# A change to a kernel

A Trainium2 kernel in raw Bass. Each change is traced through the code before it is run; then its result is given, and at the end why.

## The inputs

The reference program's inputs, by name, type and shape:

~~~text
x: float32 [4, 1024, 256]
ctx_1024: float32 [4, 64, 256]
g_xattn: float32 [1]
g_ffn: float32 [1]
L0_xattn_Wq: float32 [256, 256]
L0_xattn_Wk: float32 [256, 256]
L0_xattn_Wv: float32 [256, 256]
L0_xattn_gru_wih: float32 [768, 256]
L0_xattn_gru_whh: float32 [768, 256]
L0_xattn_gru_bih: float32 [768]
L0_xattn_gru_bhh: float32 [768]
L0_xattn_slot_norm_w: float32 [256]
L0_xattn_input_norm_w: float32 [256]
L0_ffn_gate_w: float32 [16, 256]
L0_ffn_up_w: float32 [16, 1024, 256]
L0_ffn_up_b: float32 [16, 1024]
L0_ffn_gw: float32 [16, 1024, 256]
L0_ffn_gb: float32 [16, 1024]
L0_ffn_down_w: float32 [16, 256, 1024]
L0_ffn_down_b: float32 [16, 256]
L0_ffn_sh_gate_w: float32 [512, 256]
L0_ffn_sh_up_w: float32 [512, 256]
L0_ffn_sh_down_w: float32 [256, 512]
~~~

## The kernel

This version passes the check below. Parts that the changes do not touch are left out, as marked.

~~~python
import concourse.bass as bass
from concourse import mybir
from contextlib import ExitStack
F32 = mybir.dt.float32
F32R = mybir.dt.float32r
F16 = mybir.dt.float16
I32 = mybir.dt.int32
U32 = mybir.dt.uint32
ALU = mybir.AluOpType
ACT = mybir.ActivationFunctionType
AX = mybir.AxisListType.X
P = 128
GROUP = 512
BLK = GROUP // P
RSQRT_MAGIC = 0x5F3759DF
class Steps:
    def __init__(self, eng, sem, done=0):
        self.eng, self.sem, self.n = eng, sem, done
    def add(self, ins):
        ins.then_inc(self.sem, 1)
        self.n += 1
    def wait(self):
        self.eng.wait_ge(self.sem, self.n)
    def do(self, ins):
        self.add(ins)
        self.wait()
# ... lines 27 to 33 left out
def flamingo_kernel(nc, x, ctx_tok, tanh_in, wq, wk_t, wv_t, wih_t, whh_t, vectors, gate_t,
                    w_expert, gate_b, up_b, down_b, w_shared, out):
    T, D = x.shape
    M = ctx_tok.shape[0]
    B = 4
    MB = M // B
    KC = D // P
    G = T // GROUP
    PAIRS = B // 2
    GPP = G // PAIRS
# ... lines 44 to 47 left out
    with ExitStack() as whole:
# ... lines 49 to 54 left out
        def sem(name):
            return whole.enter_context(nc.semaphore(name))
# ... lines 57 to 61 left out
        slots = ssb("slots", [P, KC, T])
# ... lines 63 to 123 left out
        with ExitStack() as setup:
# ... lines 125 to 149 left out
            W = 3 * D // 2
# ... lines 151 to 183 left out
            def _(act):
# ... lines 185 to 201 left out
                for k in range(KC):
                    last = nc.scalar.activation(kq_f[:, k, :], bank[:, 0, k * M:(k + 1) * M], ACT.Copy,
                                                scale=scaled_w[:, k:k + 1])
# ... lines 205 to 226 left out
            def _(pool):
# ... lines 228 to 233 left out
                nc.gpsimd.affine_select(out=ident[:, :], in_=ident[:, :], compare_op=ALU.not_equal, fill=1.0,
                                        base=0, pattern=[[-1, P]], channel_multiplier=1).then_inc(c_pool, 1)
# ... lines 236 to 243 left out
                for j in range(GPP):
                    nc.gpsimd.affine_select(out=own_block[:, :, :], in_=own_block[:, :, :], compare_op=ALU.not_equal,
                                            fill=1.0, base=-BLK * j, pattern=[[-1, BLK], [0, P]],
                                            channel_multiplier=1).then_inc(c_pool, 1)
                    n += 1
                    pool.wait_ge(c_pool, n)
                for h in range(2):
                    part = pick_group[:, h, :].rearrange("p (b m) -> p b m", b=2)
                    for sign, base in ((1, -BLK * h), (-1, BLK * h + BLK - 1)):
                        nc.gpsimd.affine_select(out=part, in_=part, compare_op=ALU.is_ge, fill=0.0, base=base,
                                                pattern=[[-sign * 2 * BLK, 2], [0, MB]],
                                                channel_multiplier=sign).then_inc(c_pool, 1)
# ... lines 256 to 258 left out
                nc.gpsimd.tensor_tensor(whh_lo[:, :, :], whh_sb[:, :, :], whh_hi[:, :, :].bitcast(F32),
                                        ALU.subtract).then_inc(p_wlo, 1)
                for b in range(B):
                    lo = (b % 2) * MB
                    pool.wait_ge(a_whi, 2 + b)
                    nc.gpsimd.tensor_tensor(kq_lo[:, :, b, lo:lo + MB], kq_f[:, :, b * MB:(b + 1) * MB],
                                            kq_hi[:, :, b, lo:lo + MB].bitcast(F32), ALU.subtract).then_inc(p_wlo, 1)
# ... lines 266 to 308 left out
            def _(dve):
# ... lines 310 to 318 left out
                nc.vector.tensor_scalar(scaled_w[:, :], vecs[:, 12:14], SCALE, None, ALU.mult).then_inc(v_vec, 1)
# ... lines 320 to 331 left out
                def normalise(g):
                    for t in range(g * BLK, (g + 1) * BLK):
                        nc.vector.tensor_scalar(xs[:, t, :], xs[:, t, :], mv[:, t, 0:1], rstd[:, t:t + 1],
                                                ALU.subtract, ALU.mult).then_inc(n_x, 1)
# ... lines 336 to 342 left out
                for g in range(G1):
                    dve.wait_ge(t_x, g + 1)
                    sl = slice(g * GROUP, (g + 1) * GROUP)
                    nc.vector.tensor_copy(slots[:, :, sl], turn[:, g % 2, :, :]).then_inc(s_s0, 1)
# ... lines 347 to 350 left out
                for b in range(2):
                    dve.wait_ge(a_whi, 1 + B + b + 1)
                    nc.vector.tensor_tensor(vw_lo[rows_of(b), :, :], vw_f[rows_of(b), :, :],
                                            vw_hi[rows_of(b), :, b, :].bitcast(F32), ALU.subtract).then_inc(v_wlo, 1)
                    if b == 0:
                        first_low(dve, G1 - 1)
        with ExitStack() as loop:
# ... lines 358 to 431 left out
            def _(pe):
                def gru_unit(it, pair, g4, c, between=None):
# ... lines 434 to 436 left out
                    half = slice((g4 % 2) * GROUP, (g4 % 2 + 1) * GROUP)
# ... lines 438 to 448 left out
                    def from_attention(out, f, start):
                        cols = slice(f * P, (f + 1) * P)
# ... lines 451 to 480 left out
                def scores(s, pair, split_before):
                    for h in range(2):
                        for part in (s_hi, s_lo):
                            pe.wait_ge(part, split_before + GPP - 1 + h)
# ... lines 485 to 557 left out
            def _(act):
                def gru_unit(it, pair, g4, c, meanwhile=None):
# ... lines 560 to 562 left out
                    nc.scalar.activation(tr[:, c, :], gate_r[:, :], ACT.Tanh, bias=half_b_rz[:, c:c + 1],
                                         scale=0.5).then_inc(a_r, 1)
                    act.wait_ge(m_z, u + 1)
                    nc.scalar.activation(tz[:, c, :], gate_z[:, :], ACT.Tanh, bias=half_b_rz[:, 2 + c:3 + c],
                                         scale=0.5).then_inc(a_z, 1)
                    act.wait_ge(m_h, u + 1)
                    nc.scalar.activation(hb[:, c, :], gate_h[:, :], ACT.Identity, bias=half_b_hn[:, c:c + 1],
                                         scale=0.5).then_inc(a_h, 1)
# ... lines 571 to 574 left out
                def slots_high(it, pair, g4):
                    act.wait_ge(v_new, it * UNITS + (pair * GPP + g4) * 2 + 3)
                    sl = tokens(pair, g4)
                    nc.scalar.activation(slots_hi[:, :, sl], slots[:, :, sl], ACT.Copy).then_inc(s_hi, 1)
                def copy_rms(s, h):
                    act.wait_ge(m_rms, 2 * s + h + 1)
                    nc.scalar.activation(rms_c[:, h, :], rms_b[:, :], ACT.Copy).then_inc(a_rms, 1)
# ... lines 582 to 590 left out
                def attention_hi(s, pair, h):
                    act.wait_ge(v_attn, 2 * s + h + 1)
                    half = slice(h * GROUP, (h + 1) * GROUP)
# ... lines 594 to 628 left out
                for free in (a_r, a_z, a_h):
                    act.sem_inc(free, 1)
# ... lines 631 to 637 left out
                def first_slots(g):
                    sl = slice(g * GROUP, (g + 1) * GROUP)
                    act.wait_ge(t_x, g + 1)
                    nc.scalar.activation(slots[:, :, sl], turn_banks1(g), ACT.Copy).then_inc(s_s0, 1)
# ... lines 642 to 660 left out
            def _(dve):
                def gru_unit(it, pair, g4, c, meanwhile=None):
# ... lines 663 to 666 left out
                    nc.vector.scalar_tensor_tensor(pre[:, :], tr[:, c, :], 1.0, hb[:, c, :], ALU.add,
                                                   ALU.mult).then_inc(v_q, 1)
# ... lines 669 to 674 left out
                    nc.vector.tensor_tensor(dif[:, :], slots[:, c, sl], nn[:, c, :], ALU.subtract).then_inc(v_dif, 1)
                    dve.wait_ge(v_dif, u + 1)
                    dve.wait_ge(a_z, u + 2)
                    nc.vector.scalar_tensor_tensor(dif[:, :], tz[:, c, :], 1.0, dif[:, :], ALU.add,
                                                   ALU.mult).then_inc(v_mix, 1)
# ... lines 680 to 682 left out
                def token_rms(s, pair):
                    dve.wait_ge(s_ss, GPP * (s + 1))
                    cols = slice(pair * GPP * BLK, (pair + 1) * GPP * BLK)
# ... lines 686 to 689 left out
                    def do(ins):
                        n[0] += 1
                        ins.then_inc(v_rms if n[0] < 11 else v_rmsd, 1)
                        if n[0] < 11:
                            dve.wait_ge(v_rms, s * 10 + n[0])
                    rsqrt_steps(nc.vector, do, rms[:, :], ms[:, :], rms_t[:, :])
                    assert n[0] == 11
                def spread_steps(s):
                    dve.wait_ge(m_rmst, s + 1)
                    nc.vector.tensor_tensor(
                        spread[:, :, :], own_block[:, :, :],
                        rms_b[0:GPP * BLK, 0:P].rearrange("p (a q) -> p a q", a=1).to_broadcast([GPP * BLK, BLK, P]),
                        ALU.mult).then_inc(v_diag, 1)
                def scale_scores(s, h):
                    dve.wait_ge(m_score, 2 * s + h + 1)
                    dve.wait_ge(a_rms, 2 * s + h + 1)
                    nc.vector.tensor_tensor(expo[:, h * GROUP:(h + 1) * GROUP], score[:, h, :], rms_c[:, h, :],
                                            ALU.mult).then_inc(v_mul, 1)
                def maximum(s):
                    dve.wait_ge(v_mul, 2 * s + 2)
                    nc.vector.reduce_max(top[:, :], expo[:, :], AX).then_inc(v_top, 1)
                    dve.wait_ge(v_top, s + 1)
                    nc.vector.tensor_scalar(neg_top[:, :], top[:, :], -1.0, None, ALU.mult).then_inc(v_neg, 1)
                def token_sum(s):
# ... lines 714 to 716 left out
                    nc.vector.tensor_scalar(rsum[:, :], half_mask[:, :], rden[:, :], None, ALU.mult).then_inc(v_rsum, 1)
                def half_of(h):
                    return slice(h * GROUP, (h + 1) * GROUP)
                def csum_reciprocal(s, h, part):
                    dve.wait_ge(a_csum, 2 * s + h + 1)
                    cols = slice(part * GROUP // 2, (part + 1) * GROUP // 2)
                    nc.vector.reciprocal(csum_c[:, h, cols], csum_c[:, h, cols]).then_inc(v_rec, 1)
                def attention_half(s, h):
                    dve.wait_ge(v_rec, 4 * s + 2 * h + 2)
                    nc.vector.scalar_tensor_tensor(expo[:, half_of(h)], expo[:, half_of(h)], rden[:, :], csum_c[:, h, :],
                                                   ALU.mult, ALU.mult).then_inc(v_attn, 1)
# ... lines 728 to 735 left out
                def half_iteration(it, pair, softmax):
                    s = 2 * it + pair + 1
                    def last_low():
                        attention_lo(s - 1, pair, 1)
# ... lines 740 to 782 left out
                nc.vector.scalar_tensor_tensor(shift1[:, :], mv1[:, :, 0], -1.0, rstd1[:, :], ALU.mult,
                                               ALU.mult).then_inc(v_sh1, 1)
# ... lines 785 to 791 left out
                for g in range(G1, G):
                    sl = slice(g * GROUP, (g + 1) * GROUP)
                    dve.wait_ge(s_s0, g + 1)
                    if g < G - 1:
                        nc.vector.tensor_copy(slots_hi[:, :, sl], slots[:, :, sl]).then_inc(s_hi, 1)
# ... lines 797 to 803 left out
            def _(pool):
                def multiply(g):
                    sl = slice(g * GROUP, (g + 1) * GROUP)
                    nc.gpsimd.tensor_tensor(square[:, g % 2, :, :], slots[:, :, sl], slots[:, :, sl],
                                            ALU.mult).then_inc(s_sqk, 1)
# ... lines 809 to 814 left out
                with pool.Fori(0, ITERS - 1) as it:
                    for g in range(G):
# ... lines 817 to 824 left out
                        nc.gpsimd.tensor_tensor(slots_lo[:, :, sl], slots[:, :, sl], slots_hi[:, :, sl].bitcast(F32),
                                                ALU.subtract).then_inc(s_lo, 1)
        attention.close()
        E = gate_t.shape[1]
        CAP = -(-T // E) * 2
        WCOL = 6 * P
        FS = w_shared.shape[1]
        FE = w_expert.shape[2]
        HALF_F = FE // 2
        LAG = 2
        G_BIS = G // 2
        ROW = D + E
        BIG = 8192.0
# ... lines 838 to 844 stand in the diff
        hrows = rows[:, 0:D].rearrange("(g b p) d -> g p b d", b=BLK, p=P)
        def right(name, shape, dt=F32):
            return whole.enter_context(nc.sbuf_tensor(name, shape, dt, side="right"))
        raw = right("raw", [P, FE, WCOL])
        idx_all = right("idx_all", [P, E, BLK], U32)
        idx_in = right("idx_in", [P, BLK], U32)
        got = right("got", [P, BLK, ROW])
# ... lines 852 to 854 left out
        with ExitStack() as dense:
            lsb, lps = tensors(dense)
            sg = lsb("sg", [P, GROUP])
            thr = lsb("thr", [P, 1], I32)
            same_e = lsb("same_e", [P, P])
            before = lsb("before", [P, P])
            work = lsb("work", [P, 8, GROUP])
# ... lines 862 to 871 left out
            hid = lsb("hid", [P, 2, GROUP])
            hid_hi = lsb("hid_hi", [P, FS, GROUP], F32R)
            hid_lo = lsb("hid_lo", [P, FS, GROUP], F32R)
# ... lines 875 to 880 left out
            bit = lsb("bit", [P, 1], I32)
            cand = lsb("cand", [P, 1], I32)
            keep = lsb("keep", [P, 1], I32)
            cnt = lsb("cnt", [P, 1])
            score_t = lsb("score_t", [P, GROUP])
            tots = lsb("tots", [P, 4])
# ... lines 887 to 894 stand in the diff
            wide = lps("wide", [P, 4, 512])
            down = lps("down", [P, 2, 512])
            logit = lps("logit", [P, 512])
            small = lps("small", [P, 512])
            above = work[:, 0, :]
            tie = work[:, 1, :]
            count = work[:, 2, :]
            taken = work[:, 3, :]
            slot = work[:, 4, :]
            ones = work[:, 5, :]
            slot_i = work[:, 6, :].bitcast(I32)
# ... lines 906 to 918 stand in the diff
            p2 = sem("p2")
            t_tok, t_h = sem("t_tok"), sem("t_h")
            v2 = sem("v2")
            v_x1, v_st, v_ln, a_norm, v_norm = (sem(n) for n in ("v_x1", "v_st", "v_ln", "a_norm", "v_norm"))
            a_hf, a_hh, h_lo = sem("a_hf"), sem("a_hh"), sem("h_lo")
            v_gw, p_sh, a_sh = sem("v_gw"), sem("p_sh"), sem("a_sh")
            m_log, a_sg, t_score, a_score, w_score = (sem(n) for n in ("m_log", "a_sg", "t_score", "a_score", "w_score"))
            m_g, m_u, a_silu, v_hid, a_hid, p_lo = (sem(n) for n in ("m_g", "m_u", "a_silu", "v_hid", "a_hid", "p_lo"))
# ... lines 927 to 933 stand in the diff
            @block.sync
            def _(sp):
                def load_x(g):
                    if g >= 4:
# ... lines 938 to 948 left out
                sp.dma_start(raw[:, 0:FS, :], w_shared).then_inc(l_sh, 16)
# ... lines 950 to 955 left out
                sp.dma_start(raw[:, 0:HALF_F, :], w_expert[0, :, 0:HALF_F, :]).then_inc(l_w[0], 16)
                sp.wait_ge(a_score, 1)
                srows = rows[:, D:ROW].rearrange("(g c p) e -> c p g e", c=BLK, p=P)
                for c in range(BLK):
                    sp.dma_start(srows[c], score_t[:, c * P:(c + 1) * P].rearrange("p (g e) -> p g e", e=E))\
                        .then_inc(w_score, 16)
                def store_y(g):
# ... lines 963 to 978 stand in the diff
                    sp.wait_ge(w_rows[i], 16 * G // 2)
            def plus_x1(engine, g):
                yv = y[:, :, :].rearrange("p b (k q) -> p k b q", k=KC)
                x1 = slots[:, :, bass.ds(g * GROUP, GROUP)].rearrange("p k (b q) -> p k b q", q=P)
                engine.tensor_tensor(yv, yv, x1, ALU.add).then_inc(p_y, 1)
            @block.gpsimd
            def _(pool):
                def iota_select(dst, src, op, fill, base):
                    nc.gpsimd.affine_select(out=dst[:, :], in_=src[:, :], compare_op=op, fill=fill, base=base,
                                            pattern=[[1, P]], channel_multiplier=-1).then_inc(p2, 1)
                nc.gpsimd.memset(gw_hi[:, :, :].bitcast(F32), 0.0).then_inc(p2, 1)
                nc.gpsimd.memset(gw_lo[:, :, :].bitcast(F32), 0.0).then_inc(p2, 1)
                nc.gpsimd.memset(same_e[:, :], 0.0).then_inc(p2, 1)
                for n in range(1 - G, G):
                    pool.wait_ge(p2, 3 + n + G - 1)
# ... lines 994 to 1004 stand in the diff
                        f = g - 2
                        pool.wait_ge(a_sh, 1)
                        nc.gpsimd.tensor_tensor(sh_lo[:, f, :], raw[:, f, :], sh_hi[:, f, :].bitcast(F32),
                                                ALU.subtract).then_inc(p_sh, 1)
                    sl = slice(g * GROUP, (g + 1) * GROUP)
                    pool.wait_ge(a_hf, g + 1)
                    pool.wait_ge(a_hh, g + 1)
                    nc.gpsimd.tensor_tensor(slots_lo[:, :, sl], h_f[g % 2][:, :, :],
                                            slots_hi[:, :, sl].bitcast(F32), ALU.subtract).then_inc(h_lo, 1)
                def hidden_lo(n, f):
                    pool.wait_ge(a_hid, n + 3)
                    nc.gpsimd.tensor_tensor(hid_lo[:, f % FS, :], hid[:, f % 2, :], hid_hi[:, f % FS, :].bitcast(F32),
                                            ALU.subtract).then_inc(p_lo, 1)
                def add_x1(g):
                    pool.wait_ge(a_y, g + 2)
                    plus_x1(nc.gpsimd, g)
                pool.sem_inc(p_lo, 2)
                for f in range(LAG):
                    hidden_lo(f, f)
                with pool.Fori(0, G - 1) as g:
# ... lines 1025 to 1032 stand in the diff
                    pool.wait_ge(w_rows[i], 16 * G // 2)
                nc.gpsimd.tensor_copy(idx_in[:, :], idx_all[:, 0, :]).then_inc(p_idx, 1)
                pool.wait_ge(p_idx, 1)
                for j in range(BLK):
                    pool.indirect_dma_start(got[:, j, :], None, rows,
# ... lines 1038 to 1042 left out
            def count_mm():
                return nc.tensor.matmul(small[:, 0:1], same_e[:, :], cnt[:, :], start=True, stop=True)
            @block.tensor
            def _(pe):
                def turn_slots(g):
                    if g >= 2:
                        pe.wait_ge(v_x1, g - 1)
                    for b in range(BLK):
                        for k in range(KC):
                            c0 = g * GROUP + b * P
# ... lines 1053 to 1069 left out
                def router(g):
                    pe.wait_ge(h_lo, g + 1)
                    sl = slice(g * GROUP, (g + 1) * GROUP)
                    c0 = P - E - g * E
# ... lines 1074 to 1080 left out
                def into_hidden(n, g, f, between=None):
                    sl = bass.ds(g * GROUP, GROUP)
                    for bank, s_m, s_v, c in ((f % 2, m_g, a_silu, 0), (2 + f % 2, m_u, v_hid, 2)):
                        pe.wait_ge(s_v, n + 1)
                        m = 0
                        for k in range(KC):
                            if c == 2 and k == 1 and between is not None:
                                between()
                            cols = slice((c + k) * P, (c + k + 1) * P)
                            for w, h in ((sh_hi, slots_hi), (sh_hi, slots_lo), (sh_lo, slots_hi)):
                                m += 1
                                last = nc.tensor.matmul(wide[:, bank, :], w[:, f, cols], h[:, k, sl],
                                                        start=(m == 1), stop=(m == 3 * KC))
                        last.then_inc(s_m, 1)
                def out_of_hidden(n, g, f):
                    pe.wait_ge(p_lo, n + 3)
                    if f == 0:
                        pe.wait_ge(a_y, g + 1)
                    for b in range(BLK):
                        tok = slice(b * P, (b + 1) * P)
                        for m, (h, w) in enumerate(((hid_hi, sh_hi), (hid_lo, sh_hi), (hid_hi, sh_lo))):
                            last = nc.tensor.matmul(down[:, b // 2, (b % 2) * D:(b % 2 + 1) * D], h[:, f, tok],
                                                    w[:, f, 4 * P:6 * P], start=(f == 0 and m == 0 and b % 2 == 0),
                                                    stop=(f == FS - 1 and m == 2), skip_group_check=True)
                    last.then_inc(m_dn, 1)
                def body(g, f, between=None):
                    n = g * FS + f
                    into_hidden(n + LAG, g + (f + LAG) // FS, (f + LAG) % FS, between)
                    out_of_hidden(n, g, f)
# ... lines 1110 to 1126 left out
                pe.wait_ge(p2, 3 + 2 * G)
# ... lines 1128 to 1141 left out
                body(G_BIS, 0)
                pe.wait_ge(v_tot, 1)
                nc.tensor.matmul(small[:, 1:2], same_e[:, :], tots[:, 0:1], start=True, stop=True)
                nc.tensor.matmul(small[:, 2:3], before[:, :], tots[:, 1:2], start=True, stop=True).then_inc(m_tot, 1)
                body(G_BIS, 1)
                pe.wait_ge(v_tot, 2)
                nc.tensor.matmul(small[:, 3:4], before[:, :], tots[:, 2:3], start=True, stop=True).then_inc(m_tot, 1)
                body(G_BIS, 2)
                pe.wait_ge(v_slot, 1)
                pe.wait_ge(a_score, 1)
                for c in range(BLK):
# ... lines 1153 to 1170 stand in the diff
            @block.scalar
            def _(act):
                def normalise(g):
                    act.wait_ge(v_ln, g // 2 + 1)
                    if g >= 2:
                        act.wait_ge(w_rows[g % 2], 16 * (g // 2))
                        act.wait_ge(t_h, g - 1)
                    for b in range(BLK):
                        c0 = g * GROUP + b * P
                        i, j = g // 2 % 2, g % 2 * BLK + b
                        last = nc.scalar.activation(hg[:, g % 2, b, :].rearrange("p (k q) -> p k q", k=KC), slots[:, :, c0:c0 + P], ACT.Identity,
                                                    bias=shift2[:, i, j:j + 1], scale=rstd2[:, i, j:j + 1])
                    last.then_inc(a_norm, 1)
                def copy_h(g):
                    act.wait_ge(t_h, g + 1)
                    sl = slice(g * GROUP, (g + 1) * GROUP)
                    if g < G - 2:
                        if g >= 2:
                            act.wait_ge(h_lo, g - 1)
                        nc.scalar.activation(h_f[g % 2][:, :, :], h_banks(g)[:, :, :], ACT.Copy).then_inc(a_hf, 1)
                    nc.scalar.activation(slots_hi[:, :, sl], h_banks(g)[:, :, :], ACT.Copy).then_inc(a_hh, 1)
                def hidden(n, f):
                    act.wait_ge(m_g, n + 1)
                    act.wait_ge(v_hid, n + 1)
                    nc.scalar.activation(silu[:, f % 2, :], wide[:, f % 2, :], ACT.Silu).then_inc(a_silu, 1)
                    act.wait_ge(v_hid, n + 3)
                    act.wait_ge(m_dn, n + 1)
                    nc.scalar.activation(hid_hi[:, f % FS, :], hid[:, f % 2, :], ACT.Copy).then_inc(a_hid, 1)
                def scale_sums(g):
                    act.wait_ge(m_dn, (g + 2) * FS)
                    act.wait_ge(w_y, 16 * g + 1)
# ... lines 1202 to 1212 stand in the diff
                act.wait_ge(l_sh, 16)
                nc.scalar.activation(sh_hi[:, :, :], raw[:, 0:FS, :], ACT.Copy).then_inc(a_sh, 1)
                copy_h(1)
                for g in range(2, G, 2):
# ... lines 1217 to 1222 left out
                act.sem_inc(a_hid, 2)
# ... lines 1224 to 1226 left out
                nc.scalar.activation(sg[:, :], logit[:, :], ACT.Sigmoid).then_inc(a_sg, 1)
                nc.scalar.preload_act_table(ACT.Silu)
                hidden(0, 0)
                act.wait_ge(t_score, 1)
                nc.scalar.activation(score_t[:, :], logit[:, :], ACT.Copy).then_inc(a_score, 1)
                hidden(1, 1)
                with act.Fori(0, G_BIS + 1) as g:
# ... lines 1234 to 1244 stand in the diff
                scale_sums(G - 1)
            @block.vector
            def _(dve):
                st = Steps(dve, v2)
                def add_x(g):
                    sl = slice(g * GROUP, (g + 1) * GROUP)
                    dve.wait_ge(t_tok, g + 1)
                    dve.wait_ge(l_xg[g % 4], 16 * (g // 4 + 1))
                    for k in range(KC):
                        last = nc.vector.scalar_tensor_tensor(
                            slots[:, k, sl].rearrange("p (b q) -> p b q", q=P),
                            turn_banks(g)[:, k, :].rearrange("p (b q) -> p b q", q=P), tanh_g[:, 0:1],
                            x_of(g)[:, :, k * P:(k + 1) * P], ALU.mult, ALU.add)
                    last.then_inc(v_x1, 1)
                def statistics(g, b):
                    if b == 0:
                        dve.wait_ge(v_x1, g + 1)
                    c0 = g * GROUP + b * P
                    nc.vector.bn_stats(stats2[:, g % 2 * BLK + b, :], slots[:, :, c0:c0 + P]).then_inc(v_st, 1)
                def chain(q):
# ... lines 1265 to 1270 left out
                    def do(ins):
                        st.add(ins)
                        st.wait()
                    do(nc.vector.tensor_scalar(var2[:, :], mv2[:, :, 1], LN_EPS, None, ALU.add))
                    rsqrt_steps(nc.vector, do, rstd2[:, q % 2, :], var2[:, :], rtmp2[:, :])
                    nc.vector.scalar_tensor_tensor(shift2[:, q % 2, :], mv2[:, :, 0], -1.0, rstd2[:, q % 2, :], ALU.mult,
                                                   ALU.mult).then_inc(v_ln, 1)
                    dve.wait_ge(v_ln, q + 1)
                for q in range(G // 2):
# ... lines 1280 to 1285 left out
                    if q == 0:
                        dve.wait_ge(l_gw, 16)
                        dve.wait_ge(p2, 2)
                        nc.vector.tensor_copy(gw_hi[:, :, P - E:P], gw_f[:, :, :]).then_inc(v_gw, 1)
                        dve.wait_ge(v_gw, 1)
                        nc.vector.tensor_tensor(gw_lo[:, :, P - E:P], gw_f[:, :, :], gw_hi[:, :, P - E:P].bitcast(F32),
                                                ALU.subtract).then_inc(v_gw, 1)
                for g in (G - 2, G - 1):
                    dve.wait_ge(w_rows[g % 2], 16 * (g // 2))
                    dve.wait_ge(t_h, g - 1)
                    for b in range(BLK):
                        c0 = g * GROUP + b * P
                        i, j = g // 2 % 2, g % 2 * BLK + b
                        last = nc.vector.tensor_scalar(
                            hg[:, g % 2, b, :].rearrange("p (k q) -> p k q", k=KC), slots[:, :, c0:c0 + P],
                            rstd2[:, i, j:j + 1], shift2[:, i, j:j + 1], ALU.mult, ALU.add)
                    last.then_inc(v_norm, 1)
                dve.wait_ge(h_lo, G - 2)
                for g in (G - 2, G - 1):
                    sl = slice(g * GROUP, (g + 1) * GROUP)
                    dve.wait_ge(a_hh, g + 1)
                    nc.vector.tensor_tensor(slots_lo[:, :, sl], h_banks(g)[:, :, :], slots_hi[:, :, sl].bitcast(F32),
                                            ALU.subtract).then_inc(h_lo, 1)
                for i in range(2):
                    dve.wait_ge(w_rows[i], 16 * G // 2)
                dve.wait_ge(t_h, G)
                st.add(nc.vector.memset(ones[:, :], 1.0))
# ... lines 1313 to 1318 stand in the diff
                    dve.wait_ge(v_bis, 3 * u + 1)
                    nc.vector.tensor_scalar(slot[:, :], sg[:, :], cand[:, 0:1].bitcast(F32), 0.0, ALU.is_ge, ALU.add,
                                            accum_out=cnt[:, :]).then_inc(v_cnt, 1)
                def bisect_keep(u):
                    dve.wait_ge(m_cnt, u + 1)
                    nc.vector.tensor_scalar(keep[:, :], small[:, 0:1], float(CAP), -1.0, ALU.is_ge,
                                            ALU.mult).then_inc(v_bis, 1)
                    dve.wait_ge(v_bis, 3 * u + 2)
                    nc.vector.scalar_tensor_tensor(thr[:, :], keep[:, :], bit[:, 0:1], thr[:, :], ALU.bitwise_and,
# ... lines 1328 to 1331 left out
                def hidden(n, f):
                    dve.wait_ge(m_u, n + 1)
                    dve.wait_ge(a_silu, n + 3)
                    dve.wait_ge(a_hid, n + 1)
                    dve.wait_ge(p_lo, n + 1)
                    nc.vector.tensor_tensor(hid[:, f % 2, :], silu[:, f % 2, :], wide[:, 2 + f % 2, :],
                                            ALU.mult).then_inc(v_hid, 1)
# ... lines 1339 to 1364 left out
                st.do(nc.vector.tensor_copy(tots[:, 2:3], count[:, GROUP - 1:GROUP]))
                dve.sem_inc(v_tot, 1)
                hidden(n + 1, 1)
                dve.wait_ge(m_tot, 2)
                st.do(nc.vector.tensor_scalar(offs[:, 2:3], small[:, 3:4], -1.0 - BIG, None, ALU.add))
                st.do(nc.vector.scalar_tensor_tensor(slot[:, :], count[:, :], offs[:, 2:3], taken[:, :], ALU.add,
                                                     ALU.mult))
                nc.vector.tensor_scalar(slot[:, :], slot[:, :], BIG, None, ALU.add).then_inc(v_slot, 1)
                hidden(n + 2, 2)
                dve.wait_ge(t_slot, 1)
                st.do(nc.vector.tensor_copy(slot_i[:, :], logit[:, :]))
                st.add(nc.vector.tensor_scalar(hi_i[:, :], slot_i[:, :], 4, None, ALU.logical_shift_right))
                st.do(nc.vector.tensor_scalar(lo_i[:, :], slot_i[:, :], BW - 1, None, ALU.bitwise_and))
# ... lines 1378 to 1404 stand in the diff
        RING = 4
        AHEAD = 5
        with ExitStack() as experts:
            lsb, lps = tensors(experts)
            w_hi = lsb("w_hi", [P, FE, WCOL], F32R)
            w_lo = lsb("w_lo", [P, FE, WCOL], F32R)
            b_gate = lsb("b_gate", [P, E, FE])
            b_up = lsb("b_up", [P, E, FE])
            b_down = lsb("b_down", [P, E, D])
# ... lines 1414 to 1431 left out
            k_g, k_u, k_silu, k_hid, k_hi, k_lo, k_dn = (sem(f"k_{n}") for n in ("g", "u", "silu", "hid", "hi", "lo", "dn"))
# ... lines 1433 to 1437 left out
            def _(sp):
# ... lines 1439 to 1442 left out
                with sp.Fori(0, E - 1) as e:
                    for h in range(2):
                        sp.wait_ge(a_w, e * FE + (h + 1) * HALF_F)
                        sp.wait_ge(v_w, e * FE + (h + 1) * HALF_F)
# ... lines 1447 to 1485 left out
            def _(pe):
# ... lines 1487 to 1493 left out
                def into_hidden(e, f):
# ... lines 1495 to 1497 left out
                    for bank, free, done, c in ((egate, k_silu, k_g, 0), (eup, k_hid, k_u, 2)):
                        pe.wait_ge(free, n + 1)
# ... lines 1500 to 1506 left out
                def out_of_hidden(e, f):
                    n = e * FE + f
                    pe.wait_ge(k_lo, n + 1)
                    if f == 0:
                        pe.wait_ge(k_out, BLK * e + 1)
                    for j in range(BLK):
                        tok = slice(j * P, (j + 1) * P)
                        for m, (h, w) in enumerate(((eh_hi, w_hi), (eh_lo, w_hi), (eh_hi, w_lo))):
                            last = nc.tensor.matmul(edown[:, j // 2, (j % 2) * D:(j % 2 + 1) * D], h[:, f % RING, tok],
                                                    w[:, f, 4 * P:6 * P], start=(f == 0 and m == 0 and j % 2 == 0),
                                                    stop=(f == FE - 1 and m == 2), skip_group_check=True)
                    last.then_inc(k_dn, 1)
# ... lines 1519 to 1529 left out
                pe.sem_inc(k_dn, FE)
# ... lines 1531 to 1535 left out
            def _(act):
                def split(e, f):
                    if f % HALF_F == 0:
                        act.wait_ge(l_w[f // HALF_F], 16 * (e + 1))
                    act.wait_ge(k_dn, e * FE + f + 1)
                    nc.scalar.activation(w_hi[:, f, :], raw[:, f, :], ACT.Copy).then_inc(a_w, 1)
                def rows_hi(e):
                    act.wait_ge(t_xt, e + 1)
                    nc.scalar.activation(xt_hi[:, :, :], exps[:, :, :], ACT.Copy).then_inc(a_xt, 1)
                def expert(e, more):
                    for f in range(FE):
# ... lines 1547 to 1557 left out
                        act.wait_ge(k_dn, n + 1 + FE - RING)
                        nc.scalar.activation(eh_hi[:, f % RING, :], ehid[:, f % 2, :], ACT.Copy).then_inc(k_hi, 1)
# ... lines 1560 to 1573 left out
            def _(dve):
                def split(e, f):
                    dve.wait_ge(a_w, e * FE + f + 1)
                    nc.vector.tensor_tensor(w_lo[:, f, :], raw[:, f, :], w_hi[:, f, :].bitcast(F32),
                                            ALU.subtract).then_inc(v_w, 1)
                def rows_lo(e):
                    dve.wait_ge(a_xt, e + 1)
                    nc.vector.tensor_tensor(xt_lo[:, :, :], exps[:, :, :], xt_hi[:, :, :].bitcast(F32),
                                            ALU.subtract).then_inc(v_xt, 1)
                def take_scores(e, first=False):
                    if not first:
                        dve.wait_ge(k_yo, e)
                    nc.vector.tensor_scalar(weight[:, :, :], got[:, :, bass.ds(D + e, 1)], tanh_g[:, 1:2], None,
                                            ALU.mult).then_inc(v_wt, 1)
                def results(e, more):
# ... lines 1589 to 1592 left out
                    def scale(j):
                        return nc.vector.tensor_scalar(yo[:, j, :], yo[:, j, :], weight[:, j, :], None, ALU.mult)
                    dve.wait_ge(k_dn, (e + 2) * FE)
# ... lines 1596 to 1604 left out
                    else:
                        add_bias(0)
                        for j in range(BLK):
# ... lines 1608 to 1610 left out
                            scale(j).then_inc(k_yo, 1)
                def expert(e, more):
                    for f in range(FE):
# ... lines 1614 to 1617 left out
                        nc.vector.scalar_tensor_tensor(
                            ehid[:, f % 2, :], eup[:, f % 2, :], b_up[:, bass.ds(e, 1), f:f + 1].rearrange("p a b -> p (a b)"),
                            esilu[:, f % 2, :], ALU.add, ALU.mult).then_inc(k_hid, 1)
# ... lines 1621 to 1625 left out
                        nc.vector.tensor_tensor(eh_lo[:, f % RING, :], ehid[:, f % 2, :],
                                                eh_hi[:, f % RING, :].bitcast(F32), ALU.subtract).then_inc(k_lo, 1)
# ... lines 1628 to 1693 left out
~~~

## The check

Each version is built for the chip and then run in the instruction-level simulator with its race detector on. The run must end, and the outputs must be finite and agree with the reference within bounds. A version can fail by a data race, a semaphore race, a deadlock, NaN or inf, wrong values, a read of memory that it has not written, or a refusal by the build. The simulator fills memory that was never written with NaN and refuses most reads of bytes that still belong to an earlier tile. The race detector takes semaphore waits and drains, with what follows from them, as order. Queue order serves between TensorE's matmuls and transposes, except in the row-tile case below; on another engine it does not order a compute instruction's write after an earlier compute instruction's read, whatever the distance. It also counts as data races, when nothing orders them, two engines on one PSUM bank and 32-partition quadrant, reads included; two matmuls from different row tiles of one tiling mode into one bank and quadrant; and two Pool instructions in which different Q7 cores both read or both write the same 16 partitions, the cores being counted from each operand's start partition. A wait on an engine's compute instruction covers its earlier compute instructions. Most reads of SBUF or PSUM bytes last written under another tensor's name are refused, padding included.

## Change 1, to the kernel above

~~~diff
--- before.py
+++ after.py
@@ -838,7 +838,9 @@
         HALF_T = T // 2
         AW, BW = 32, 16
         W = BLK * G
-        HOT = W // (2 * FS)
+        HALVES = 2
+        HW = W // HALVES
+        HC = HW * E
         assert G * E == P and CAP == AW * BW and 2 * FS * G_BIS >= 30 and E % BLK == 0 and FS == BLK == 4
         rows = nc.dram_tensor("token_rows", (T, ROW), F32, kind="Internal").ap()
         ids = nc.dram_tensor("token_ids", (E, CAP), U32, kind="Internal").ap()
@@ -887,8 +889,11 @@
             offs = lsb("offs", [P, 4])
             hi_f = lsb("hi_f", [P, GROUP], F16)
             lo_f = lsb("lo_f", [P, GROUP], F16)
-            iota_i = lsb("iota_i", [P, AW], I32)
-            iota_f = lsb("iota_f", [P, AW], F16)
+            tok_h = lsb("tok_h", [P, W, E], F16)
+            part_i = lsb("part_i", [P, 1], I32)
+            part_f = lsb("part_f", [P, 1])
+            four_i = lsb("four_i", [P, BW, BLK], I32)
+            own_e = lsb("own_e", [P, BW, BLK])
             tok_i = lsb("tok_i", [P, W], I32)
             tok_f = lsb("tok_f", [P, W])
             ids_sb = lsb("ids_sb", [P, E // BLK, BW], U32)
@@ -906,13 +911,20 @@
             hi_i = work[:, 7, :].bitcast(I32)
             lo_i = work[:, 0, :].bitcast(I32)
             h_f = (silu, hid)
-            hot_b = work[:, :, :].rearrange("p a b -> p (a b)").bitcast(F16).rearrange("p (w e b) -> p w (e b)", e=E, b=BW)
-            HOT_F = HOT * E * AW // 2
-            free = [got[:, :, :].rearrange("p b c -> p (b c)")]
-            free += [raw[:, HALF_F:FE, :].rearrange("p f c -> p (f c)")[:, i * HOT_F:] for i in range(3)]
-            free += [slots[:, k, i * HOT_F:] for k in range(KC) for i in range(G_BIS * GROUP // HOT_F)]
-            hot_a = [part[:, 0:HOT_F].bitcast(F16).rearrange("p (w e a) -> p w (e a)", e=E, a=AW) for part in free]
-            assert len(hot_a) * HOT == W
+            flat_raw = raw[:, HALF_F:FE, :].rearrange("p f c -> p (f c)")
+            flat_got = got[:, :, :].rearrange("p b c -> p (b c)")
+            diag = sg[:, 0:E * BW].rearrange("p (q b e) -> p q b e", b=BW, e=BLK)
+            ids_f = sg[:, E * BW:E * BW + E // BLK * BW].rearrange("p (q b) -> p q b", b=BW)
+            QS = E // BLK
+            def digits(part, n):
+                return part.bitcast(F16).rearrange("p (w q n e) -> p (w q) n e", q=QS, n=n, e=BLK)
+            HOT_A, HOT_B = HC * AW // 2, HC * BW // 2
+            HOT_K = HOT_A // KC
+            hot_a0 = digits(work[:, :, :].rearrange("p a b -> p (a b)"), AW)
+            hot_a1 = slots[:, :, 0:HOT_K].bitcast(F16).rearrange("p k (w n e) -> p k w n e", n=AW, e=BLK)
+            hot_b0 = digits(flat_raw[:, 0:HOT_B], BW)
+            hot_b1 = (digits(flat_raw[:, HOT_B:HOT_B + HOT_B // 2], BW), digits(flat_got[:, 0:HOT_B // 2], BW))
+            assert HOT_B * 3 // 2 <= HALF_F * WCOL and HOT_B // 2 <= BLK * ROW and HOT_K <= G_BIS * GROUP
             l_sh, l_gw = sem("l_sh"), sem("l_gw")
             l_xg = [sem(f"l_xg{i}") for i in range(4)]
             w_rows = [sem(f"w_rows{i}") for i in range(2)]
@@ -927,7 +939,7 @@
             m_dn, a_y, p_y = sem("m_dn"), sem("a_y"), sem("p_y")
             v_cnt, m_cnt, v_bis, v_bit = sem("v_cnt"), sem("m_cnt"), sem("v_bis"), sem("v_bit")
             v_tot, m_tot, v_slot, t_slot = sem("v_tot"), sem("m_tot"), sem("v_slot"), sem("t_slot")
-            v_hot, a_hot, m_ids, v_ids, w_ids = (sem(n) for n in ("v_hot", "a_hot", "m_ids", "v_ids", "w_ids"))
+            v_one, v_hot, m_ids, v_ids, w_ids = (sem(n) for n in ("v_one", "v_hot", "m_ids", "v_ids", "w_ids"))
             block = dense.enter_context(nc.Block())
             def x_of(g):
                 return x_pairs[g // 2 % 2][:, g % 2, :, :]
@@ -963,16 +975,17 @@
                     sp.wait_ge(p_y, g + 1)
                     sp.dma_start(out[bass.ds(g * GROUP, GROUP), :].rearrange("(b p) d -> p b d", p=P),
                                  y[:, :, :]).then_inc(w_y, 16)
-                with sp.Fori(0, G - 1) as g:
+                with sp.Fori(0, G - 2) as g:
                     store_y(g)
                 sp.wait_ge(v_ids, 1)
-                idv = ids.rearrange("(q f) (a b) -> f a q b", f=BLK, b=BW)
-                for f in range(BLK):
-                    sp.dma_start(idv[f], ids_sb[f * AW:(f + 1) * AW, :, :]).then_inc(w_ids, 16)
-                sp.wait_ge(w_ids, 16 * BLK)
+                idv = ids.rearrange("(q f) (a b) -> a f q b", f=BLK, b=BW)
+                for q in range(E // BLK):
+                    sp.dma_start(idv[:, :, q, :], ids_sb[:, q, :]).then_inc(w_ids, 16)
+                sp.wait_ge(w_ids, 16 * E // BLK)
                 sp.dma_start(idx_all[:, :, :], ids.rearrange("e (p j) -> p e j", j=BLK)).then_inc(l_idx, 16)
-                sp.wait_ge(m_ids, 1)
+                sp.wait_ge(m_ids, HALVES)
                 sp.dma_start(raw[:, HALF_F:FE, :], w_expert[0, :, HALF_F:FE, :]).then_inc(l_w[1], 16)
+                store_y(G - 2)
                 store_y(G - 1)
                 sp.wait_ge(w_score, 16 * BLK)
                 for i in range(2):
@@ -994,11 +1007,11 @@
                     iota_select(same_e, same_e, ALU.not_equal, 1.0, -E * n)
                 pool.wait_ge(p2, 3 + 2 * G - 1)
                 iota_select(before, same_e, ALU.is_ge, 0.0, -1)
-                nc.gpsimd.iota(iota_i[:, :], pattern=[[1, AW]], base=0, channel_multiplier=0).then_inc(p2, 1)
+                nc.gpsimd.iota(part_i[:, :], pattern=[[0, 1]], base=0, channel_multiplier=1).then_inc(p2, 1)
+                nc.gpsimd.iota(four_i[:, :, :], pattern=[[0, BW], [1, BLK]], base=0, channel_multiplier=0).then_inc(p2, 1)
                 nc.gpsimd.iota(tok_i[:, :], pattern=[[P, BLK], [GROUP, G]], base=-HALF_T,
                                channel_multiplier=1).then_inc(p2, 1)
-                pool.wait_ge(p2, 3 + 2 * G + 2)
-                nc.gpsimd.tensor_copy(iota_f[:, :], iota_i[:, :]).then_inc(p2, 1)
+                pool.wait_ge(p2, 3 + 2 * G + 3)
                 nc.gpsimd.tensor_copy(tok_f[:, :], tok_i[:, :]).then_inc(p2, 1)
                 for g in range(G - 2):
                     if g >= 2:
@@ -1025,8 +1038,6 @@
                     for f in range(FS):
                         hidden_lo(g * FS + f + LAG, f + LAG)
                     add_x1(g)
-                for f in range(FS - LAG):
-                    hidden_lo((G - 1) * FS + f + LAG, f + LAG)
                 pool.wait_ge(l_idx, 16)
                 pool.wait_ge(w_score, 16 * BLK)
                 for i in range(2):
@@ -1153,18 +1164,30 @@
                     last = nc.tensor.transpose(logit[:, c * P:(c + 1) * P], slot[:, c * P:(c + 1) * P], ident[:, :])
                 last.then_inc(t_slot, 1)
                 body(G_BIS, 3)
+                def token_ids(i):
+                    pe.wait_ge(v_hot, i + 1)
+                    for q in range(E // BLK):
+                        for w in range(HW):
+                            wq = w * QS + q
+                            if i == 0:
+                                hot_a, hot_b = hot_a0[:, wq], hot_b0[:, wq]
+                            else:
+                                half = HW * QS // 2
+                                hot_a, hot_b = hot_a1[:, wq // half, wq % half], hot_b1[wq // half][:, wq % half]
+                            last = nc.tensor.matmul(small[:, q * BW * BLK:(q + 1) * BW * BLK],
+                                                    hot_a.rearrange("p a e -> p (a e)"),
+                                                    hot_b.rearrange("p b e -> p (b e)"),
+                                                    start=(i == 0 and q == 0 and w == 0),
+                                                    stop=(i == HALVES - 1 and w == HW - 1), skip_group_check=True)
+                    last.then_inc(m_ids, 1)
                 for g in range(G_BIS + 1, G - 1):
                     for f in range(FS):
                         body(g, f)
+                        if (g, f) == (G - 3, FS - 1):
+                            token_ids(0)
+                        if (g, f) == (G - 2, FS - 2):
+                            token_ids(1)
                 body(G - 1, 0)
-                pe.wait_ge(a_hot, W)
-                for q in range(E // BLK):
-                    for w in range(W):
-                        last = nc.tensor.matmul(small[:, q * BLK * BW:(q + 1) * BLK * BW],
-                                                hot_a[w // HOT][:, w % HOT, q * P:(q + 1) * P],
-                                                hot_b[:, w, q * BLK * BW:(q + 1) * BLK * BW],
-                                                start=(w == 0), stop=(w == W - 1))
-                last.then_inc(m_ids, 1)
                 body(G - 1, 1)
                 for f in range(FS - LAG, FS):
                     out_of_hidden((G - 1) * FS + f, G - 1, f)
@@ -1202,11 +1225,6 @@
                     nc.scalar.activation(y[:, :, :].rearrange("p b d -> p (b d)"),
                                          down[:, :, :].rearrange("p a c -> p (a c)"), ACT.Copy,
                                          scale=tanh_g[:, 1:2]).then_inc(a_y, 1)
-                def token_numbers(i):
-                    act.wait_ge(v_hot, 2 * (i + 1))
-                    for w in range(i * HOT, (i + 1) * HOT):
-                        nc.scalar.activation(hot_b[:, w, :], hot_b[:, w, :], ACT.Copy,
-                                             scale=tok_f[:, w:w + 1]).then_inc(a_hot, 1)
                 normalise(0)
                 normalise(1)
                 copy_h(0)
@@ -1234,11 +1252,9 @@
                     for f in range(FS):
                         hidden(g * FS + f + LAG, f + LAG)
                     scale_sums(g)
-                act.wait_ge(p2, 3 + 2 * G + 4)
                 for g in range(G_BIS + 1, G - 1):
                     for f in range(FS):
                         hidden(g * FS + f + LAG, f + LAG)
-                        token_numbers((g - G_BIS - 1) * FS + f)
                     scale_sums(g)
                 hidden(G * FS - 2, FS - 2)
                 hidden(G * FS - 1, FS - 1)
@@ -1313,6 +1329,13 @@
                 st.add(nc.vector.memset(thr[:, :], 0))
                 st.do(nc.vector.memset(bit[:, :], 1 << 29))
                 dve.sem_inc(v_hid, 2)
+                dve.wait_ge(p2, 3 + 2 * G + 4)
+                st.add(nc.vector.tensor_copy(own_e[:, :, :], four_i[:, :, :]))
+                st.do(nc.vector.tensor_scalar(part_i[:, :], part_i[:, :], BLK - 1, None, ALU.bitwise_and))
+                st.do(nc.vector.tensor_copy(part_f[:, :], part_i[:, :]))
+                st.add(nc.vector.tensor_scalar(own_e[:, :, :], own_e[:, :, :], part_f[:, :], None, ALU.is_equal))
+                st.add(nc.vector.tensor_copy(
+                    tok_h[:, :, :], tok_f[:, :].rearrange("p (w a) -> p w a", a=1).to_broadcast([P, W, E])))
                 dve.wait_ge(a_sg, 1)
                 def bisect_count(u):
                     nc.vector.tensor_scalar(cand[:, :], bit[:, :], thr[:, 0:1], None, ALU.bitwise_or).then_inc(v_bis, 1)
@@ -1378,27 +1401,56 @@
                 st.add(nc.vector.tensor_copy(hi_f[:, :], hi_i[:, :]))
                 st.do(nc.vector.tensor_copy(lo_f[:, :], lo_i[:, :]))
                 hidden(n + 3, 3)
-                dve.wait_ge(p2, 3 + 2 * G + 4)
                 dve.wait_ge(p_y, G_BIS)
-                for i in range(W // HOT):
-                    ws = slice(i * HOT * E, (i + 1) * HOT * E)
-                    for hot, dig, width in ((hot_b[:, i * HOT:(i + 1) * HOT, :], lo_f, BW),
-                                            (hot_a[i][:, :, :], hi_f, AW)):
-                        nc.vector.tensor_tensor(
-                            hot.rearrange("p w (e a) -> p (w e) a", e=E),
-                            dig[:, ws].rearrange("p (t a) -> p t a", a=1).to_broadcast([P, HOT * E, width]),
-                            iota_f[:, 0:width].rearrange("p (a w) -> p a w", a=1).to_broadcast([P, HOT * E, width]),
-                            ALU.is_equal).then_inc(v_hot, 1)
-                    hidden(n + 4 + i, i % FS)
+                def planes_a(i, part):
+                    ws = slice(i * HC, (i + 1) * HC)
+                    for a in range(part * AW // 2, (part + 1) * AW // 2):
+                        if i == 0:
+                            nc.vector.tensor_scalar(hot_a0[:, :, a, :], hi_f[:, ws].rearrange("p (w e) -> p w e", e=BLK),
+                                                    float(a), None, ALU.is_equal)
+                        else:
+                            nc.vector.tensor_scalar(hot_a1[:, :, :, a, :],
+                                                    hi_f[:, ws].rearrange("p (k w e) -> p k w e", k=KC, e=BLK),
+                                                    float(a), None, ALU.is_equal)
+                def planes_b(i):
+                    parts = (hot_b0,) if i == 0 else hot_b1
+                    cols = HC // len(parts)
+                    for b in range(BW):
+                        for j, part in enumerate(parts):
+                            ws = slice(i * HC + j * cols, i * HC + (j + 1) * cols)
+                            last = nc.vector.tensor_scalar(part[:, :, b, :],
+                                                           lo_f[:, ws].rearrange("p (w e) -> p w e", e=BLK),
+                                                           float(b), None, ALU.is_equal)
+                    last.then_inc(v_one, 1)
+                    dve.wait_ge(v_one, i + 1)
+                    for j, part in enumerate(parts):
+                        c0 = i * HC + j * cols
+                        tok = tok_h[:, :, :].rearrange("p w e -> p (w e)")[:, c0:c0 + cols]
+                        tok = tok.rearrange("p (w a e) -> p w a e", a=1, e=BLK).to_broadcast([P, cols // BLK, BW, BLK])
+                        last = nc.vector.tensor_tensor(part, part, tok, ALU.mult)
+                    last.then_inc(v_hot, 1)
+                for i in range(HALVES):
+                    for part in range(2):
+                        planes_a(i, part)
+                        hidden(n + 4 + 3 * i + part, (3 * i + part) % FS)
+                    planes_b(i)
+                    hidden(n + 6 + 3 * i, (3 * i + 2) % FS)
+                hidden(n + 10, 2)
+                dve.wait_ge(m_ids, HALVES)
+                st.do(nc.vector.tensor_tensor(
+                    diag[:, :, :, :], small[:, 0:E * BW].rearrange("p (q b e) -> p q b e", b=BW, e=BLK),
+                    own_e[:, :, :].rearrange("p (a b) e -> p a b e", a=1).to_broadcast([P, E // BLK, BW, BLK]), ALU.mult))
+                st.do(nc.vector.reduce_sum(ids_f[:, :, :], diag[:, :, :, :], AX))
+                nc.vector.tensor_scalar(ids_sb[:, :, :], ids_f[:, :, :], float(HALF_T), None, ALU.add).then_inc(v_ids, 1)
+                hidden(n + 11, 3)
+                def last_low(n, f):
+                    dve.wait_ge(a_hid, n + 3)
+                    nc.vector.tensor_tensor(hid_lo[:, f % FS, :], hid[:, f % 2, :], hid_hi[:, f % FS, :].bitcast(F32),
+                                            ALU.subtract).then_inc(p_lo, 1)
                 hidden(G * FS - 2, FS - 2)
-                dve.wait_ge(m_ids, 1)
-                for f in range(BLK):
-                    pr = slice(f * AW, (f + 1) * AW)
-                    last = nc.vector.tensor_scalar(
-                        ids_sb[pr, :, :], small[pr, 0:E * BW].rearrange("p (q f b) -> p q f b", f=BLK, b=BW)[:, :, f, :],
-                        float(HALF_T), None, ALU.add)
-                last.then_inc(v_ids, 1)
+                last_low(G * FS - 2, FS - 2)
                 hidden(G * FS - 1, FS - 1)
+                last_low(G * FS - 1, FS - 1)
                 dve.wait_ge(a_y, G + 1)
                 plus_x1(nc.vector, G - 1)
         state.close()
~~~

### Trace

1. Hunks in diff order.
- Constants: `HOT` gives way to `HALVES`, `HW`, `HC`.
- SBUF tensors: `iota_i`/`iota_f` out; `tok_h`, `part_i`, `part_f`, `four_i`, `own_e` in.
- Views: `hot_a0` on `work`, `hot_a1` on `slots`, `hot_b0`/`hot_b1` on `raw` and `got`, `diag`/`ids_f` on `sg`.
- Semaphores: `a_hot` out, `v_one` in.
- SP: store loop one shorter, id stores per `q`, `m_ids` wait at 2, `store_y(G - 2)` later.
- Pool: other iotas; the last two `hidden_lo` calls removed.
- PE: `token_ids(0)` and `token_ids(1)` in bank `small`.
- ACT: `token_numbers` removed.
- DVE: setup of `own_e`/`tok_h`, planes, diagonal sum, `last_low` incrementing `p_lo`.

2. Sizes. `G * E == P` and `CAP == 512` with `CAP = -(-T // E) * 2` give G=8, E=16, T=4096, W=32. So HW=16, HC=256, QS=4, HOT_A=4096, HOT_B=2048, HOT_K=2048. `work` has 8*512=4096 floats, which `hot_a0` fills: 8192 F16 = 64 * 32 * 4. `hot_a1` covers slots columns 0 to 2047 for each k, 32 wq per k. `hot_b0` is 64 wq of 16*4; each `hot_b1` part is 32 wq. `got` has 4*272=1088 columns and 1024 are used. `sg` needs 256+64=320 of 512. All fit.

3. Does planes code overwrite live data? `lo_i` is work row 0 and `hi_i` is row 7; both are last read by the two copies to `hi_f` and `lo_f`, and `st.do` on the second waits for both. PE's read of `slot` ended before `dve.wait_ge(t_slot, 1)`. Slots groups 0 to 3 are last read by `plus_x1`, and `dve.wait_ge(p_y, G_BIS)` covers four of those. These writes are ordered.

4. Do digits agree? Column c*128 + g*16 + e equals w*16 + 4q + f, and the views use wq = 4w+q with e=f. `tok_i` has pattern `[[P, BLK], [GROUP, G]]`, the same w order. Matmul output partition is 4a+f and column q*64 + 4b + f'; `own_e` keeps f = partition & 3. Token values -2048 to 2047 are exact in F16. The sum over f' leaves the id, then `float(HALF_T)` is added. Values agree.

5. PSUM flags in `small`. `start` is true only at i=0, q=0, w=0. The PSUM page of the Trainium skill says that such a matmul clears the bits of the whole bank over the quadrants written, here all four, so the first matmuls for q=1 to 3 overwrite and later ones add. Between the two `token_ids` calls PE writes only `wide` and `down`. DVE reads `small` after `dve.wait_ge(m_ids, HALVES)`. Nothing clears a bit midway.

6. The `p2` count: 3 memsets, 15 selects, `before`, three iotas, `tok_f`: 3+16+3 = 22 = `3 + 2 * G + 3` before the copy, 23 after. DVE waits for 23 before `tok_f`, `part_i` and `four_i` are read. `own_e` is copied from `four_i`, and the following `st.do` waits cover it. Each new tensor is written first.

7. Deadlock around `token_ids`? DVE's n is 18, since n+11 is followed by 30. Order on DVE: planes_a(0), hidden 22, planes_a(0), hidden 23, planes_b(0), hidden 24, planes_a(1), hidden 25, planes_a(1), hidden 26, planes_b(1), hidden 27, 28, then the `m_ids` wait. PE runs `token_ids(0)` after body 23, which issues hidden 25's matmuls and needs `v_hid` 26, that is hidden 23. It runs `token_ids(1)` after body 26, which needs hidden 26. Both `v_hot` values come next on DVE without more from PE. Hidden 29 needs body 27, after `token_ids(1)`. No cycle.

8. SP: the id stores follow `v_ids`, `store_y(6)` follows them, and in this block only `scale_sums(7)` needs that store. Its chain to `m_ids` has no link back, so no cycle. `idv[:, :, q, :]` has shape [32,4,16] against [128,16] in `ids_sb`: equal element order, 4a+f. Whether the builder wants equal shapes is not shown in the printed lines.

9. Now `p_lo`. Pool does `pool.sem_inc(p_lo, 2)`, then `hidden_lo` 0 and 1, then in `Fori(0, G - 1)` 2 to 29. So Pool's increment for index n brings the count to n+3: lo(28) gives 31, lo(29) gives 32. `last_low(30)` and `last_low(31)` on DVE should be 33 and 34. What orders DVE's first increment after Pool's lo(29)?

10. DVE before `last_low(30)`: `hidden(30)` waits `p_lo` >= 31, so only lo(28) is known. `last_low(30)` itself waits `a_hid` >= 33, that is ACT's hidden 30. ACT's hidden 30 follows hidden 29 and `scale_sums(6)`, which waits `m_dn` >= 32. Does this bring in lo(29)? The first wait `m_dn >= n + 1` at n=0 and `(g + 2) * FS` imply a seed of 4, so 32 means out_of_hidden(27), which needed `p_lo` >= 30. ACT's further `w_y` wait concerns an earlier group's store, after add_x1(5), which Pool runs before lo(26). PE's into_hidden(30) is in body 28, before out_of_hidden(28). None of these passes through lo(29).

11. Pool's lo(29) waits `a_hid` >= 32, already met when ACT finished hidden 29, but nothing waits for Pool to complete it. So at count 31 either Pool's lo(29) or DVE's `last_low(30)` may make it 32.

12. Who waits at 32? PE in out_of_hidden(29), `pe.wait_ge(p_lo, n + 3)`, and DVE in `hidden(31)`, `dve.wait_ge(p_lo, n + 1)`. Either may be met by DVE's own increment. PE would then read `hid_lo[:, 1, :]` before Pool wrote it, and hidden(31) would overwrite `hid[:, 1, :]` while Pool still reads it. Another handover of this kind in the kernel, `h_lo`, has `dve.wait_ge(h_lo, G - 2)` before DVE's increments; `last_low` has only the `a_hid` wait. The finding stands.

13. `last_low(31)`: it follows hidden(31)'s wait at 32, which has the same ambiguity, so it repairs nothing. The remaining reuse, `raw[HALF_F:FE]` by the `l_w[1]` load, is closed by `sp.wait_ge(m_ids, HALVES)`, and `got` is refilled only after `l_idx`, which follows `v_ids`.

14. Weighing: the fault is two engines' unordered increments on `p_lo` with waits at 32 that either can meet. This is a property of the order and does not depend on Pool's actual speed. The data hazards on `hid` and `hid_lo` follow from it, so a semaphore race is the likelier first report, a data race second. The shape of the id store is a smaller doubt. The forecast is a failure by a semaphore race.

Verdict before the run: it fails with a semaphore race (chance of passing: 17 in 100).

### Result

The version failed with a semaphore race.

~~~text
SemaphoreRace: DVE (I-5450) increments semaphore 212:p_lo from 32 to 33 and is not ordered after PE (I-4488)'s wait for it >= 32, which can be met by Pool (I-3496) (incremented it to 32) and also by this update: on hardware the wait may pass after either.
~~~

## Trying a fix

Steps 10 to 12 found this: DVE's I-5450 is `last_low(30)`, taking `p_lo` from 32 to 33; Pool's I-3496 is lo(29), and PE's I-4488 waits for 32 in out_of_hidden(29). `last_low` has to wait for `n + 2` before its increment, which also frees hidden(31).

~~~diff
--- before.py
+++ after.py
@@ -1445,4 +1445,5 @@
                 hidden(n + 11, 3)
                 def last_low(n, f):
+                    dve.wait_ge(p_lo, n + 2)
                     dve.wait_ge(a_hid, n + 3)
                     nc.vector.tensor_tensor(hid_lo[:, f % FS, :], hid[:, f % 2, :], hid_hi[:, f % FS, :].bitcast(F32),
~~~

For n=30 the wait is 32, reached only through Pool's lo(29), so DVE's first increment follows everything that PE's wait counts; for n=31 it is 33, DVE's own earlier increment. Lo(29) needs `a_hid` 32 and nothing later from DVE, so no cycle arises. What remains is a fault that the stop hid, in the id store or in the values; the trace's sizes and counts make that the smaller likelihood. Chance of passing: 86 in 100.

The patched version passed the check.

The run confirms that ordering `last_low` behind Pool's index 29 ends the race, and shows no second fault; the patched version was not run on a chip. This is a cure: 32 again stands for Pool's finished work. It gives up the overlap of Pool's index 29 with DVE's `last_low(30)`. The instruction names in the cause rest on the counts. The added wait is not the only possible mend: a semaphore of DVE's own for the last two indices, with PE waiting on it there, would also part the two counts.

## Why change 1 failed

The deciding rule comes from counting waits: an increment that a `wait_ge` did not count, but that could also meet it, must be ordered after that wait, or after the increments that it counted. DVE's first increment had neither order.

Before the change `p_lo` counted Pool's work alone, in Pool's order, after `pool.sem_inc(p_lo, 2)`, so each count named one finished index.

Results on a chip could go wrong (not run): the code lets PE read `hid_lo[:, 1, :]` before Pool has written it, since engines meet only through semaphores.

The trace in hindsight. Steps 9 to 12 decided it, and they hold: the count n+3, Pool's 32 at index 29, DVE's entry bounded only at 31, and the waiter on PE. The numbers `n` = 18 and `p2` = 23 hold when recounted.

Step 10's `m_dn` seed of 4 was inferred, as the line that sets it is left out.

Step 8's doubt about the shape of the id store is settled: the failing version was built and ran, and the patched version keeps that store. The second hazard named in step 12, on `hid` in `hidden(31)`, is absent from the patched version, where only Pool raises `p_lo` to 32.

To carry over. When the tail of a loop's work moves to another engine but keeps the old completion semaphore, find the last count the old engine owes and check that the new engine's first increment is ordered behind it, or behind every wait for that count; otherwise a wait at that count is ambiguous.
